# A change to a kernel

A Trainium2 kernel in raw Bass. Each change is traced through the code before it is run; then its result is given, and at the end why.

## The inputs

From the reference program:

~~~python
kernel_name = 'mk_gnn_resnorm_d4_gnn_r32_d0b686'
~~~

The reference program's inputs, by name, type and shape:

~~~text
x: float32 [3125, 256]
src: int32 [50000]
dst: int32 [50000]
edge_attr_3: float32 [50000, 3]
edge_weight: float32 [50000]
L0_gnn_weight: float32 [512, 256]
L0_gnn_bias: float32 [256]
L1_gnn_W: float32 [256, 256]
L1_gnn_a_src: float32 [8, 32]
L1_gnn_a_dst: float32 [8, 32]
L1_gnn_edge_W: float32 [256, 3]
L1_gnn_edge_b: float32 [256]
L1_gnn_bias: float32 [256]
L2_gnn_W_gcn: float32 [256, 64]
L2_gnn_b_gcn: float32 [64]
L2_gnn_g0: float32 [64]
L2_gnn_beta0: float32 [64]
L2_gnn_W1: float32 [64, 256]
L2_gnn_a_src1: float32 [4, 64]
L2_gnn_a_dst1: float32 [4, 64]
L2_gnn_b1: float32 [256]
L2_gnn_g1: float32 [256]
L2_gnn_beta1: float32 [256]
L2_gnn_W2: float32 [256, 256]
L2_gnn_a_src2: float32 [4, 64]
L2_gnn_a_dst2: float32 [4, 64]
L2_gnn_b2: float32 [256]
L2_gnn_g2: float32 [256]
L2_gnn_beta2: float32 [256]
L3_gnn_l0_w1: float32 [256, 256]
L3_gnn_l0_b1: float32 [256]
L3_gnn_l0_g1: float32 [256]
L3_gnn_l0_be1: float32 [256]
L3_gnn_l0_w2: float32 [256, 256]
L3_gnn_l0_b2: float32 [256]
L3_gnn_l0_g2: float32 [256]
L3_gnn_l0_be2: float32 [256]
L3_gnn_l1_w1: float32 [256, 256]
L3_gnn_l1_b1: float32 [256]
L3_gnn_l1_g1: float32 [256]
L3_gnn_l1_be1: float32 [256]
L3_gnn_l1_w2: float32 [256, 256]
L3_gnn_l1_b2: float32 [256]
L3_gnn_l1_g2: float32 [256]
L3_gnn_l1_be2: float32 [256]
L3_gnn_l2_w1: float32 [256, 256]
L3_gnn_l2_b1: float32 [256]
L3_gnn_l2_g1: float32 [256]
L3_gnn_l2_be1: float32 [256]
L3_gnn_l2_w2: float32 [256, 256]
L3_gnn_l2_b2: float32 [256]
~~~

## The kernel

This version passes the check below. Parts that the changes do not touch are left out, as marked.

~~~python
from contextlib import ExitStack
import concourse.bass as bass
from concourse import mybir
P = 128
N = 3125
NT = 25
NP = NT * P
E = 50000
ET = 392
EB, EQ = 4, 98
S = ET + NT - 1
SB, SQ = 4, 104
UN, HU = 16, 8
RS = 96
RING = [0, 1, 2, 3, 4, 7]
CW = 512
NC = 7
# ... lines 18 to 21 left out
CT = 4
HOLD, GRP = 8, 5
NG = NT // GRP
# ... lines 25 to 29 left out
D = 256
GW = 272
DC = D // P
BIG = 1.0e30
# ... lines 34 to 43 left out
NODE_CHUNKS = [(c * 512, min(512, NP - c * 512)) for c in range((NP + 511) // 512)]
# ... lines 45 to 57 left out
def build(nc, a):
    with ExitStack() as ctx:
# ... lines 60 to 67 left out
        cols = shared_sb[:, UN * GW:UN * GW + 2 * NP].rearrange("p (c n) -> p c n", c=2)
# ... lines 69 to 71 left out
        accum = sb("accum", [P, NT, GW])
# ... lines 73 to 82 left out
        alpha = score_sb[:, NT * GW:NT * GW + S * 8].rearrange("p (s h) -> p s h", s=S)
        peak = score_sb[:, NT * GW + S * 8:NT * GW + 2 * S * 8].rearrange("p (s h) -> p s h", s=S)
# ... lines 85 to 96 left out
        reset_f = sb("reset_f", [SQ, SB, P])
        reset_r = sb("reset_r", [SQ, SB, P])
        with_first = sb("with_first", [SQ, SB, P])
        with_last = sb("with_last", [SQ, SB, P])
        carry_ok = sb("carry_ok", [8, S + 1])
        through_f = sb("through_f", [8, S])
        through_r = sb("through_r", [8, S])
# ... lines 104 to 106 left out
        ident = sb("ident", [P, P])
        before = sb("before", [P, P])
# ... lines 109 to 111 left out
        small = sb("small", [P, NT, 8])
        deg = sb("deg", [P, NT, 2])
        weights = sb("weights", [P, 4, GW])
# ... lines 115 to 120 left out
        bnsc = sb("bnsc", [P, 2, 4])
        attr_w = sb("attr_w", [AK, D])
        attr_wb = sb("attr_wb", [AK, D], BF16)
        carry_c = sb("carry_c", [SQ, SB, 8])
# ... lines 125 to 130 left out
        flat_p = score_sb[:, NT * GW + S * 8:NT * GW + 2 * S * 8]
        mixed = flat_p[:, 0:2 * QU * 8 * MIX].rearrange("p (r u w) -> p r u w", r=2, u=QU * 8)
        apart = flat_p[:, 2176:2176 + 2 * QU * P].rearrange("p (h e) -> p h e", h=2)
# ... lines 134 to 140 stand in the diff
        src_b = flat_a[:, 0:152].bitcast(BF16)[:, 0:3 * 4 * NT].rearrange("p (m h t) -> p m h t", m=3, h=4)
        dst_b = flat_a[:, 152:152 + NT * 12].bitcast(BF16).rearrange("p (t m h) -> p t m h", t=NT, m=3)
        src_b8 = flat_a[:, 6400:6400 + 3 * 8 * NT // 2].bitcast(BF16).rearrange("p (m n) -> p m n", m=3)
# ... lines 144 to 155 left out
        ew_g = flat_a[0:SQ, 1024:1536].rearrange("p (b e) -> p b e", b=SB)
        srow_i = flat_c[0:SQ, 2048:2560].rearrange("p (b e) -> p b e", b=SB).bitcast(I32)
        attr_g = flat_c[0:SQ, 2560:4608].rearrange("p (b e) -> p b e", b=SB)
        attr_b = flat_a[0:SQ, 3072:3072 + SB * 6 * P].bitcast(BF16).rearrange("p (b m e) -> p b m e", b=SB, m=3)
# ... lines 160 to 167 stand in the diff
        same_f, same_r = [v[:, :, :].rearrange("p b e -> p (b e)") for v in (reset_f, reset_r)]
        neigh_t = flat_a[:, 0:NT * D].rearrange("p (t c n) -> p t c n", t=NT, c=DC)
        l0 = resid[:, :, :].rearrange("p t d -> p (t d)")
        wide0 = flat_a[:, 2048:2560].bitcast(BF16).rearrange("p (h e) -> p h e", h=2)
# ... lines 172 to 217 left out
        ps = ctx.enter_context(nc.psum_tensor("ps", [P, 8, 512], F32))
# ... lines 219 to 240 left out
        step_mm = sem("step_mm")
# ... lines 242 to 248 left out
        adj_in = [sem(f"adj_in{r}") for r in range(HOLD)]
# ... lines 250 to 252 left out
        def by_layer(name, *counts):
            return [(f"{name}{k}", c) for k, c in enumerate(counts)]
# ... lines 255 to 258 left out
        gin = [(n, 2 * len(NODE_CHUNKS)) for n in ("gin_mm1_0", "gin_mm2_0", "gin_mm1_1", "gin_mm2_1", "gin_mm1_2")]
        norms = [(n, 1) for n in ("gcn", "gat1", "gat2", "gin0a", "gin0b", "gin1a", "gin1b", "gin2a")]
        rooted = [("ln0", NG), ("deg", 1), ("ln1", NG)] + [(n, 1) for n in ("bn_gcn", "bn_gat1", "bn_gat2")] + [("ln2", NC)] + [(n, 1) for n in ("bn_gin0a", "bn_gin0b",
                                   "bn_gin1a", "bn_gin1b", "bn_gin2a")] + [("ln3", NG)]
# ... lines 263 to 271 stand in the diff
                  [(f"{n}{k}", c) for k in (1, 2) for n, c in (("gat_in", NC), ("self_sub", 1), ("gat_out", NG))] + [("elu2", NC)],
                  [("weighted1", 2), ("self_w1", 1), ("weighted2", 2), ("self_w2", 1)], [("apart", S // QU), ("gaps", 3 * (S // HU))], [("x1_back", 16), ("x2_back", 16)], [("step_mask", EB), ("te", 1), ("adj_rows", 1), ("adj_ev", 1), ("keys", 1), ("attr_split", 1), ("pre", 1)], [("te_ps", 1), ("adj_tp", 1), ("steps_ps", 1), ("early_one", 1)],
# ... lines 274 to 279 left out
        for group in shared:
            base, signal = 0, sem("s_" + group[0][0])
# ... lines 282 to 284 left out
        def done(name):
            if name not in stage:
                stage[name] = (sem("s_" + name), 0)
            return stage[name][0]
        def count(name, n):
            return done(name), stage[name][1] + n
# ... lines 291 to 321 left out
        def _(sp):
# ... lines 323 to 365 left out
            for g in range(NG):
# ... lines 367 to 371 left out
                for k in range(NACC):
                    into = flat_a[:, g * GRP * D:(g + 1) * GRP * D] if k == 0 else group_in[g][k - 1]
# ... lines 374 to 441 left out
            def ring_in(into, lap, first, last):
                for j in range(first, last):
                    at = lap * NC * GRP + j
                    n, g = (j % 2, j // 2) if into == "gin" and j < 2 * GRP else (j // GRP, j % GRP)
                    if at >= HOLD:
                        sp.wait_ge(adj_used, at - HOLD + 1)
                    put(ring[into][:, at % HOLD, :, :].rearrange("p c w -> p (c w)"), adj_view[SEQ[n], g], adj_in[at % HOLD])
            def own_rows(k):
                sp.wait_ge(step_mm, RS + k * S + (LAPS - 1) * RS + 3 * HU)
# ... lines 451 to 453 left out
            put(weights[:, 2:4, 0:64], a["L2_gnn_W_gcn"].rearrange("(c p) n -> p c n", p=P), done("ld_gcn"))
            for u in range(NACC):
                sp.wait_ge(moved[u], counts_at[u])
            sp.wait_ge(step_mm, RS + (LAPS - 1) * RS + 3 * HU)
# ... lines 458 to 468 stand in the diff
            own_rows(1)
            score_rows(2)
            own_rows(2)
            sp.wait_ge(step_mm, RS + 2 * S + (LAPS - 1) * RS + 6 * HU)
            put(resid[:, :, :], t_resid.rearrange("(t p) d -> p t d", p=P), done("x2_back"))
            for l in range(3):
                if l == 0:
                    sp.wait_ge(*count("gat_out2", NG))
# ... lines 477 to 479 left out
                else:
                    sp.wait_ge(*count(f"gin_mm2_{l - 1}", 2 * len(NODE_CHUNKS)))
# ... lines 482 to 492 left out
        def _(pool):
# ... lines 494 to 541 left out
            def gathers(g, tab, w, ready, n):
# ... lines 543 to 552 left out
                def into(i, h, first=False):
# ... lines 554 to 583 left out
        def _(pe):
# ... lines 585 to 591 left out
            def tiles_of(first, n):
                pe.load(tn_regs[0:n], tn_i[0:1, bass.ds(first, n)])
                return [pe.snap(r, min_val=0, max_val=NT - 1) for r in tn_regs[0:n]]
# ... lines 595 to 667 left out
            def first_layer_nodes():
# ... lines 669 to 674 left out
                for g in range(NG + 2):
# ... lines 676 to 683 left out
                    if g >= 2:
# ... lines 685 to 689 left out
                        for t in now:
                            pe.wait_ge(*count("node_turn_ev", turn_at["l1", t] + 1))
# ... lines 692 to 704 stand in the diff
                pe.load(tn_regs, tn_i[0:1, bass.ds(first, UN)])
                return [pe.snap(r, min_val=0, max_val=NT - 1) for r in tn_regs]
            def look_up(k, H):
# ... lines 708 to 753 left out
                else:
                    with pe.Fori(0, S // UN // 2) as i:
# ... lines 756 to 786 stand in the diff
                    for b in range(SB):
                        mm = pe.transpose(ps[0:SQ, h, b * P:(b + 1) * P], alpha[:, b * SQ:(b + 1) * SQ, h], ident[:, :])
                    mm.then_inc(done(f"al_t{k}"), 1)
                pe.wait_ge(*count(f"scan_f{k}", 4))
                for b in range(SB):
                    mm = pe.transpose(ps[0:4, 4, b * SQ:(b + 1) * SQ], run_f[:, :, b * P + P - 1], ident[0:SQ, 0:SQ])
                mm.then_inc(done(f"ends{k}"), 1)
                pe.wait_ge(*count(f"scan_r{k}", 4))
                for b in range(SB):
                    mm = pe.transpose(ps[0:4, 7, b * SQ:(b + 1) * SQ], run_max[:, :, b * P], ident[0:SQ, 0:SQ])
                mm.then_inc(done(f"ends{k}"), 1)
                for way, into in enumerate((into_f, into_r)):
                    pe.wait_ge(*count(f"carried{k}", way + 1))
                    for b in range(SB):
                        mm = pe.transpose(ps[0:SQ, 5 + way, b * 8:b * 8 + 4], into[0:4, b * SQ:(b + 1) * SQ], ident[0:4, 0:4])
                    mm.then_inc(done(f"carry_t{k}"), 1)
                for b in range(SB):
                    pe.wait_ge(*count(f"segs_done{k}", b + 1))
# ... lines 805 to 850 left out
            def gin_sum(l, turned):
# ... lines 852 to 893 left out
                for i in range(3, NC):
                    main(i)
                    fold(i - 1)
# ... lines 897 to 909 stand in the diff
            for k in (1, 2):
                pe.wait_ge(*count(f"ld_gat{k}", 16))
                pe.wait_ge(*count(f"folded{k}", 1))
                node_rows(f"gat{k}", (0,) if k == 1 else (2, 3), 64 if k == 1 else P, GW, lambda t: count(f"gat_in{k}", t // CT + 1))
# ... lines 914 to 919 left out
            pe.wait_ge(*count("norm2", NC))
            for l in range(3):
                def turned(t):
                    for u in range(0, CT) if t == 0 else range(t + CT - 1, min(t + CT, NT)):
                        pe.wait_ge(*count(f"gin_h{l - 1}", u // CT + 1))
                        if u >= CT:
                            pe.wait_ge(*count(f"rest_gin{l}", u - CT + 1))
                        for c in range(DC):
                            mm = pe.transpose(ps[:, 4 + u % 4, c * P:c * P + P], accum_t[:, c, u * P:(u + 1) * P], ident[:, :])
                        mm.then_inc(done(f"gint{l - 1}_tp"), 1)
# ... lines 930 to 950 left out
        def _(act):
# ... lines 952 to 996 left out
            def turned(name, p, c, dst, bank=0, tiles=range(NT)):
                for t in tiles:
                    act.wait_ge(*count(name + "_tp", t + 1))
                    act.activation(dst[0:p, 0:c, t * P:(t + 1) * P], ps[0:p, bank + t % 4, 0:c * P].rearrange("p (c n) -> p c n", c=c),
                                   ACT.Copy).then_inc(done(name + "_ev"), 1)
            def root(name):
                act.wait_ge(*count("var_" + name, 1))
                src, dst = roots[name]
                act.activation(dst, src, ACT.Sqrt).then_inc(done("std_" + name), 1)
            def rows_out(name, w, scale=None, tiles=range(NT)):
                for t in tiles:
                    act.wait_ge(*count(name + "_mm", t + 1))
                    act.activation(hrows[:, t, 0:w], ps[:, 4 + t % 4, 0:w], ACT.Copy,
                                   scale=1.0 if scale is None else scale(t)).then_inc(done(name + "_ev"), 1)
# ... lines 1011 to 1030 left out
            def first_indices(g):
                if g > 0:
                    act.wait_ge(step_mm, RS + S * g)
                for h in range(RS // HU):
                    index(g, 0, h)
            def one_hot(g, i, h):
# ... lines 1037 to 1042 left out
                act.activation(onehot[:, pair, :], onehot[:, pair, :], ACT.Relu, bias=ones[:, 0:1], scale=-1.0).then_inc(oh_ready, 1)
            def edge_weights(g, i, h):
                now = bass.ds(RS * i + HU * h, HU)
                now_w = ps[:, 5 + h % 2, 0:HU * 8].rearrange("p (u c) -> p u c", u=HU)
                act.activation(now_w, alpha[:, now, :], ACT.Copy)
                act.activation(around[g][place(g, i, h)][:, :, D:D + 8], alpha[:, now, :], ACT.Copy).then_inc(w_ready, 1)
            def first_one_hots(g):
# ... lines 1050 to 1060 stand in the diff
                act.memzero(flat_a[:, 6080:NT * GW])
                act.wait_ge(*count(f"scan_r{k}", 4))
                act.wait_ge(*count(f"ends{k}", 1))
                act.memzero(flat_a[:, 0:2048])
                act.wait_ge(*count(f"carry_t{k}", 2))
                act.memzero(flat_a[:, 4352:6080])
                act.wait_ge(*count(f"alpha_sub{k}", 1))
                act.activation(alpha[:, 0:SQ, 0:4], alpha[:, 0:SQ, 0:4], ACT.Exp).then_inc(done(f"exp{k}"), 1)
# ... lines 1069 to 1072 left out
                act.wait_ge(*count(f"alpha_sub{k}", 2))
                act.activation(alpha[:, SQ:S, 0:4], alpha[:, SQ:S, 0:4], ACT.Exp).then_inc(done(f"exp{k}"), 1)
                act.wait_ge(*count(f"weighted{k}", 2))
            def prepare(g):
                lap = RS // HU
                def after(i, h, to_index=None):
# ... lines 1079 to 1081 left out
                    edge_weights(g, *at)
                    act.wait_ge(step_mm, RS + S * g + RS * i + HU * h + HU)
# ... lines 1084 to 1093 stand in the diff
                for h in range(lap):
                    tail = h - place(g, LAPS, 0)
# ... lines 1096 to 1098 left out
            def keep_rows(ready, n):
                act.wait_ge(*count(ready, n))
                act.dma_start(t_resid.rearrange("(t p) d -> p t d", p=P), resid[:, :, :]).then_inc(done("kept"), 16)
            def split(name, n, src, p0, rest, p1, ready, ahead=None):
                for t in range(n + 1):
                    if ahead is not None:
                        ahead(t)
                    if t < n:
                        act.wait_ge(*ready(t))
                        act.activation(p0(t), src(t), ACT.Copy).then_inc(done("p0_" + name), 1)
# ... lines 1109 to 1120 stand in the diff
                act.activation(dst, ps[:, n % 4, 0:D].rearrange("p (c n) -> p c n", c=DC), ACT.Copy).then_inc(done("node_turn_ev"), 1)
            def first_layer_nodes():
                for g in range(NG + 2):
# ... lines 1124 to 1126 left out
                    if 1 <= g <= NG:
                        now = slice(GRP * (g - 1), GRP * g)
                        act.wait_ge(*count("var_ln0", g))
                        act.activation(small[:, now, 1], small[:, now, 0], ACT.Sqrt).then_inc(done("std_ln0"), 1)
                    if g >= 2:
# ... lines 1132 to 1138 left out
                        for t in now:
                            n = product_at["l1", t]
                            act.wait_ge(*count("node_mm", n + 1))
                            act.activation(hrows[:, t, 0:GW], ps[:, 4 + n % 4, 0:GW], ACT.Copy).then_inc(done("l1_ev"), 1)
            def normalise(k, n, now):
                act.wait_ge(*count(f"ln{k}", n))
                for t in now:
                    last = act.activation(resid[:, t, :], resid[:, t, :], ACT.Identity, bias=small[:, t, 3:4], scale=small[:, t, 2:3])
                last.then_inc(done(f"norm{k}"), 1)
# ... lines 1148 to 1151 left out
            put_table(0)
            first_indices(0)
# ... lines 1154 to 1178 stand in the diff
                  lambda g: count("carry_ev_gcn", 1))
# ... lines 1180 to 1188 stand in the diff
                    last = act.activation(cols[:, c, n0:n0 + w], cols[:, c, n0:n0 + w], ACT.Identity, bias=bnsc[:, c, 3:4], scale=bnsc[:, c, 0:1])
                last.then_inc(done(f"elu_x{k}"), 1)
            def raised(k, j):
                n0, w = NODE_CHUNKS[j]
# ... lines 1193 to 1200 stand in the diff
                act.wait_ge(*count("kept", 32))
                gat_weights(k)
                prepare(k)
                act.wait_ge(*count(f"self_sub{k}", 1))
                act.activation(small[:, :, 0:4], small[:, :, 0:4], ACT.Exp).then_inc(done(f"self_w{k}"), 1)
# ... lines 1206 to 1226 left out
            def biased(name, dst, bias):
                n = 0
                for n0, w in NODE_CHUNKS:
                    for m in range(DC):
                        act.wait_ge(*count(name, n + 1))
                        act.activation(dst[:, m, n0:n0 + w], ps[:, 4 + n % 4, 0:w], ACT.Identity,
                                       bias=vec(bias, m)).then_inc(done(name + "_ev"), 1)
                        n += 1
            def relu_scaled(name, buf, ready, j):
                n0, w = NODE_CHUNKS[j]
# ... lines 1237 to 1270 left out
        def _(dve):
            chain = [0]
            def link(ins):
                chain[0] += 1
                ins.then_inc(dv, 1)
                dve.wait_ge(dv, chain[0])
# ... lines 1277 to 1432 left out
            def spread(k, now):
                for t in now:
                    last = dve.bn_stats(stats[:, t, 0:6], resid[:, t, :])
                link(last)
                for t in now:
                    last = dve.bn_aggr(mv[:, t, :], stats[:, t, 0:6])
                link(last)
                at = slice(now[0], now[-1] + 1)
                dve.tensor_scalar(small[:, at, 0], mv[:, at, 1], LN_EPS, None, ALU.add).then_inc(done(f"var_ln{k}"), 1)
# ... lines 1442 to 1446 left out
            group = lambda g: range(GRP * g, GRP * g + GRP)
# ... lines 1448 to 1462 left out
            def node_scores(k, H, name):
# ... lines 1464 to 1472 left out
                else:
                    src = node_s[:, :, 0:4].rearrange("p t h -> p h t")
# ... lines 1475 to 1484 left out
            def edge_scores(k, H):
# ... lines 1486 to 1501 left out
                def of_edges(i, q):
# ... lines 1503 to 1518 left out
                    dve.tensor_reduce(alpha[:, now, :], by_head, AX.X, ALU.add).then_inc(done("sc_dv"), 1)
# ... lines 1520 to 1531 left out
                            of_nodes(2 * i + q // 4, q % 4)
# ... lines 1533 to 1577 stand in the diff
                for h in range(4):
                    dve.wait_ge(*count(f"al_t{k}", h + 1))
                    dve.tensor_tensor_scan(run_f[:, h, :], same_f, ps[0:SQ, h, 0:SB * P], -BIG, ALU.add, ALU.max).then_inc(done(f"scan_f{k}"), 1)
# ... lines 1581 to 1594 stand in the diff
                dve.wait_ge(*count(f"scan_r{k}", 4))
                dve.wait_ge(*count(f"carry_t{k}", 1))
                link(dve.tensor_copy(carry_c[:, :, 0:4], ps[0:SQ, 5, 0:8 * SB].rearrange("p (b h) -> p b h", b=SB)[:, :, 0:4]))
# ... lines 1598 to 1601 left out
                dve.wait_ge(*count(f"carry_t{k}", 2))
                link(dve.tensor_copy(carry_c[:, :, 4:8], ps[0:SQ, 6, 0:8 * SB].rearrange("p (b h) -> p b h", b=SB)[:, :, 0:4]))
                for b in range(SB):
                    for h in range(4):
                        last = joined(1, with_last, b, h)
                    last.then_inc(done(f"segs_done{k}"), 1)
                near, far = slice(0, SQ), slice(SQ, S)
                run_of = ps[:, 0:4, 0:S].rearrange("p h s -> p s h")
                dve.wait_ge(*count(f"peak_t{k}", SB))
                link(dve.tensor_tensor(peak[:, near, 0:4], run_of[:, near, :], peak[:, near, 4:8], ALU.max))
                dve.tensor_tensor(alpha[:, near, 0:4], alpha[:, near, 0:4], peak[:, near, 0:4], ALU.subtract).then_inc(done(f"alpha_sub{k}"), 1)
# ... lines 1613 to 1617 left out
            def far_weights(k):
                far = slice(SQ, S)
                dve.wait_ge(*count(f"exp{k}", 2))
                dve.tensor_tensor(alpha[:, far, 4:8], alpha[:, far, 0:4], peak[:, far, 0:4], ALU.mult).then_inc(done(f"weighted{k}"), 1)
            def add_up(g, w, H):
                def prepare(i, h):
# ... lines 1624 to 1630 left out
                    dve.tensor_tensor(v, v, now_w[:, :, 0:H].unsqueeze(3).to_broadcast([P, HU, H, D // H]), ALU.mult).then_inc(msg_ready, 1)
                def add(i, h):
                    step = RS * i + HU * h
                    dve.load(tn_regs, tn_i[0:1, bass.ds(step, HU)])
                    for u in range(HU):
                        at = dve.snap(tn_regs[u], min_val=0, max_val=NT - 1)
                        dve.wait_ge(step_mm, S * g + step + u + RS + 1)
                        dve.wait_ge(step_acc, S * g + step + u + len(RING))
                        bank = ps[:, RING[(HU * h + u) % len(RING)], 0:w]
                        to = accum[:, bass.ds(at, 1), 0:w]
                        dve.tensor_tensor(to, to, bank.unsqueeze(1), ALU.add).then_inc(step_acc, 1)
                lap = RS // HU
# ... lines 1643 to 1648 stand in the diff
                        add(i, h)
                for h in range(lap):
# ... lines 1651 to 1657 left out
            def split(name, n, src, p0, rest, p1, p2):
                for t in range(n + 1):
                    if t < n:
                        dve.wait_ge(*count("p0_" + name, t + 1))
                        dve.tensor_tensor(rest(t), src(t), p0(t), ALU.subtract).then_inc(done("rest_" + name), 1)
                    if t > 0:
                        dve.wait_ge(*count("p1_" + name, t))
                        dve.tensor_tensor(p2(t - 1), rest(t - 1), p1(t - 1), ALU.subtract).then_inc(done("split_" + name), 1)
# ... lines 1666 to 1719 left out
            for g in range(NG):
                now = span(group(g))
                dve.wait_ge(*count("node_turn", turn_at["l1", group(g)[-1]] + 1))
                dve.tensor_tensor(resid[:, now, :], resid[:, now, :], row("L1_gnn_bias").unsqueeze(1).to_broadcast([P, GRP, D]), ALU.add
# ... lines 1724 to 1730 stand in the diff
            dve.wait_ge(*count("kept", 16))
            dve.wait_ge(*count("early_one", 1))
# ... lines 1733 to 1740 left out
            dve.reciprocal(deg[:, :, 1], deg[:, :, 1]).then_inc(done("dinv"), 1)
            dve.wait_ge(*count("x1_back", 16))
            for g in range(NG + 1):
                if g < NG:
                    now = span(group(g))
# ... lines 1746 to 1754 stand in the diff
            dve.wait_ge(adj_used, GRP)
            dve.tensor_reduce(c_gcn, ps[:, 0:2, 0:192].rearrange("p v (m d) -> p v d m", m=3), AX.X, ALU.add).then_inc(done("carry_ev_gcn"), 1)
# ... lines 1757 to 1775 left out
            for k in (1, 2):
# ... lines 1777 to 1804 left out
                def below(j):
                    n0, w = NODE_CHUNKS[j]
                    dve.wait_ge(*count(f"elu_x{k}", j + 1))
                    dve.tensor_scalar(accum_t[:, :, n0:n0 + w], cols[:, :, n0:n0 + w], -1.0, None, ALU.min).then_inc(done(f"elu_neg{k}"), 1)
                def joined(j):
                    n0, w = NODE_CHUNKS[j]
                    dve.wait_ge(*count(f"elu_exp{k}", j + 1))
                    dve.scalar_tensor_tensor(cols[:, :, n0:n0 + w], cols[:, :, n0:n0 + w], -1.0, accum_t[:, :, n0:n0 + w], ALU.max, ALU.add
                                             ).then_inc(done("gat_in2" if k == 1 else "elu2"), 1)
# ... lines 1814 to 1861 left out
def kernel(**inputs):
# ... lines 1863 to 1867 left out
    def tiles(x, fill, n):
# ... lines 1869 to 1871 left out
    src, dst = v["src"].astype(np.int32), v["dst"].astype(np.int32)
# ... lines 1873 to 1903 left out
~~~

## The check

Each version is built for the chip and then run in the instruction-level simulator with its race detector on. The run must end, and the outputs must be finite and agree with the reference within bounds. A version can fail by a data race, a semaphore race, a deadlock, NaN or inf, wrong values, a read of memory that it has not written, or a refusal by the build. The simulator fills memory that was never written with NaN and refuses most reads of bytes that still belong to an earlier tile.

## Change 1, to the kernel above

~~~diff
--- before.py
+++ after.py
@@ -134,7 +134,6 @@
         hot_t = flat_o[:, 0:2 * QU * P].rearrange("p (h e) -> p h e", h=2)
         hot_k = flat_s[:, 1024:1024 + 2 * QU * P].bitcast(BF16).rearrange("p (h n e) -> p h n e", h=2, n=2)
         enc = accum[:, 0:16, 0:D]
-        segs = accum[0:SQ, :, :].rearrange("p t w -> p (t w)")[:, 0:8 * SB * P].rearrange("p (h b e) -> p h b e", h=8, b=SB)
         flat_a = accum[:, :, :].rearrange("p t w -> p (t w)")
         flat_h = score_sb[:, 0:NT * GW]
         wide = flat_a[:, 16 * GW:16 * GW + UN * P].bitcast(BF16).rearrange("p (q n e) -> p q n e", q=UN // QU, n=2)
@@ -160,8 +159,8 @@
         mask_t = flat_c[0:EQ, 4608:4608 + EB * S].rearrange("p (b s) -> p b s", b=EB)
         tmp = flat_a[:, 0:2048]
         first_keys, last_keys = flat_o[0:8, 1024:1024 + S], flat_o[0:8, 1440:1440 + S]
-        carry, carry2 = flat_a[0:8, 4352:4352 + S + 2], flat_a[0:8, 4800:4800 + S]
         edge_keys = flat_c[0:SQ, 6272:6272 + 2 * SB * 8].rearrange("p (n b e) -> p n b e", n=2, b=SB)
+        run_8 = flat_a[0:SQ, 0:8 * SB * P].rearrange("p (h e) -> p h e", h=8)
         run_f, run_max = [flat_a[0:SQ, j * 2048:(j + 1) * 2048].rearrange("p (h e) -> p h e", h=4) for j in range(2)]
         carried_f, carried_r = flat_a[0:8, 4352:4352 + S + 2], flat_a[0:8, 5216:5216 + S + 2]
         into_f, into_r = flat_a[0:8, 4800:4800 + S], flat_a[0:8, 5664:5664 + S]
@@ -263,9 +262,9 @@
         shared = [runs("_tp", *turns), runs("_ev", *turns), runs("_mm", *products), runs("_ev", *products),
                   gin, runs("_ev", *gin), [("var_" + n, c) for n, c in rooted], [("std_" + n, c) for n, c in rooted],
                   [("bnsc_" + n, c) for n, c in norms],
-                  by_layer("al_t", 8, 4, 4), by_layer("scan_f", 8, 4, 4), by_layer("scan_r", 8, 4, 4), by_layer("peak_t", 8, 4, 4),
-                  by_layer("peak_ev", 8, 1, 1), by_layer("ends", 2, 2, 2), by_layer("carried", 2, 2, 2), by_layer("carry_t", 2, 2, 2),
-                  by_layer("segs_done", 1, 4, 4), by_layer("lrelu", 1, 1, 1), by_layer("alpha_sub", 1, 2, 2), by_layer("exp", 1, 2, 2),
+                  by_layer("al_t", 8, 4, 4), by_layer("scan_f", 8, 4, 4), by_layer("scan_r", 8, 4, 4), by_layer("peak_t", 4, 4, 4),
+                  [(f"peak_ev{k}", 1) for k in (1, 2)], by_layer("ends", 2, 2, 2), by_layer("carried", 2, 2, 2), by_layer("carry_t", 2, 2, 2),
+                  by_layer("segs_done", 4, 4, 4), by_layer("lrelu", 1, 1, 1), by_layer("alpha_sub", 2, 2, 2), by_layer("exp", 3, 2, 2),
                   by_layer("scores", 1, 1, 1), by_layer("ln", NG, NG, NC, NG), by_layer("gin_z", NC, NC, NC), by_layer("gin_h", NC, NC), by_layer("norm", NG, NG, NC, NG),
                   [(f"elu_neg{k}", NC) for k in (1, 2)], [(f"elu_exp{k}", NC) for k in (1, 2)], [(f"elu_x{k}", NC) for k in (1, 2)],
                   [(f"elu_bias{k}", 1) for k in (1, 2)],
@@ -458,11 +457,11 @@
             put(resid[:, :, :], t_resid.rearrange("(t p) d -> p t d", p=P), done("x1_back"))
             for u in range(NACC):
                 sp.wait_ge(gath[u], counts_at[NACC + u] + 16 * GU * (S // (NACC * GU)))
-            sp.wait_ge(*count("norm1", 1))
-            ring_in("gcn", 0, 0, 3)
+            sp.wait_ge(step_mm, RS + S)
+            ring_in("gcn", 0, 0, HOLD)
             sp.wait_ge(*count("gcn_ev", NT))
             put(weights[0:64, 0, 0:D], a["L2_gnn_W1"], done("ld_gat1"))
-            ring_in("gcn", 0, 3, NC * GRP)
+            ring_in("gcn", 0, HOLD, NC * GRP)
             score_rows(1)
             sp.wait_ge(*count("gcn_mm", NT))
             put(weights[:, 2:4, 0:D], a["L2_gnn_W2"].rearrange("(c p) n -> p c n", p=P), done("ld_gat2"))
@@ -692,13 +691,13 @@
                             product("l1", t, [(cols[:, c, t * P:(t + 1) * P], weights[:, c, 0:GW]) for c in range(DC)])
                 pe.wait_ge(*count("l1_ev", NT))
             first_layer_nodes()
-            def node_rows(name, chunks, p, w, ready, tiles=range(NT)):
+            def node_rows(name, chunks, p, w, ready, tiles=range(NT), src=lambda j, t: cols[:, j, t * P:(t + 1) * P]):
                 for t in tiles:
                     pe.wait_ge(*ready(t))
                     if t >= 4:
                         pe.wait_ge(*count(name + "_ev", t - 3))
                     for j, c in enumerate(chunks):
-                        mm = pe.matmul(ps[:, 4 + t % 4, 0:w], cols[0:p, j, t * P:(t + 1) * P], weights[0:p, c, 0:w],
+                        mm = pe.matmul(ps[:, 4 + t % 4, 0:w], src(j, t)[0:p], weights[0:p, c, 0:w],
                                        start=(j == 0), stop=(j == len(chunks) - 1))
                     mm.then_inc(done(name + "_mm"), 1)
             def tiles_at(first):
@@ -756,31 +755,33 @@
                         for half in range(2):
                             sixteen_steps(2 * i + half, half)
                 pe.wait_ge(*count("dst_used", 4 * (S // UN) * (k + 1) + 2))
-            def max_segments(k, H):
-                pe.wait_ge(*count(f"lrelu{k}", 1))
-                for h in range(H):
+            def max_of_layer1_runs():
+                pe.wait_ge(*count("lrelu0", 1))
+                for h in range(8):
                     if h >= 4:
-                        pe.wait_ge(*count(f"scan_f{k}", h - 3))
+                        pe.wait_ge(*count("scan_f0", h - 3))
                     for b in range(SB):
                         mm = pe.transpose(ps[0:SQ, h % 4, b * P:(b + 1) * P], alpha[:, b * SQ:(b + 1) * SQ, h], ident[:, :])
-                    mm.then_inc(done(f"al_t{k}"), 1)
-                for way, at in (("f", P - 1), ("r", 0)):
-                    pe.wait_ge(*count(f"scan_{way}{k}", H))
+                    mm.then_inc(done("al_t0"), 1)
+                pe.wait_ge(*count("scan_f0", 8))
+                for b in range(SB):
+                    mm = pe.transpose(ps[0:8, 4, b * SQ:(b + 1) * SQ], run_8[:, :, b * P + P - 1], ident[0:SQ, 0:SQ])
+                mm.then_inc(done("ends0"), 1)
+                pe.wait_ge(*count("scan_r0", 8))
+                for b in range(SB):
+                    mm = pe.transpose(ps[0:8, 7, b * SQ:(b + 1) * SQ], run_8[:, :, b * P], ident[0:SQ, 0:SQ])
+                mm.then_inc(done("ends0"), 1)
+                for way, into in enumerate((into_f, into_r)):
+                    pe.wait_ge(*count("carried0", way + 1))
                     for b in range(SB):
-                        mm = pe.transpose(ps[0:H, 4, b * SQ:(b + 1) * SQ], segs[:, 0:H, b, at], ident[0:SQ, 0:SQ])
-                    mm.then_inc(done(f"ends{k}"), 1)
-                    pe.wait_ge(*count(f"carried{k}", 1 if way == "f" else 2))
-                    for b in range(SB):
-                        mm = pe.transpose(ps[0:SQ, 5, b * 8:b * 8 + H], carry2[0:H, b * SQ:(b + 1) * SQ], ident[0:H, 0:H])
-                    mm.then_inc(done(f"carry_t{k}"), 1)
-                pe.wait_ge(*count(f"segs_done{k}", 1))
-                for h in range(H):
-                    if h >= 4:
-                        pe.wait_ge(*count(f"peak_ev{k}", h - 3))
-                    for b in range(SB):
-                        mm = pe.transpose(ps[:, h % 4, b * SQ:(b + 1) * SQ], segs[:, h, b, :], ident[0:SQ, 0:SQ])
-                    mm.then_inc(done(f"peak_t{k}"), 1)
-                pe.wait_ge(*count(f"peak_ev{k}", H))
+                        mm = pe.transpose(ps[0:SQ, 5 + way, b * 8:b * 8 + 8], into[:, b * SQ:(b + 1) * SQ], ident[0:8, 0:8])
+                    mm.then_inc(done("carry_t0"), 1)
+                for b in range(SB):
+                    pe.wait_ge(*count("segs_done0", b + 1))
+                    for h in range(8):
+                        mm = pe.transpose(ps[:, h, b * SQ:(b + 1) * SQ], run_8[:, h, b * P:(b + 1) * P], ident[0:SQ, 0:SQ])
+                    mm.then_inc(done("peak_t0"), 1)
+                pe.wait_ge(*count("alpha_sub0", 2))
             def max_of_runs(k):
                 pe.wait_ge(*count(f"lrelu{k}", 1))
                 for h in range(4):
@@ -897,13 +898,13 @@
                 fold(NC - 1)
             pe.wait_ge(*count("ld_attrw", 16))
             look_up(0, 8)
-            max_segments(0, 8)
+            max_of_layer1_runs()
             add_up(0, D + 9)
             pe.wait_ge(*count("ld_gcn", 16))
             for g in range(NG):
                 now = range(GRP * g, GRP * g + GRP)
                 turn("x2", D, lambda t, c: resid[:, t, c * P:c * P + P], 0, lambda t: count("norm1", t // GRP + 1), now)
-                node_rows("gcn", (2, 3), P, 64, lambda t: count("x2_ev", t + 1), now)
+                node_rows("gcn", (2, 3), P, 64, lambda t: count("x2_ev", t + 1), now, lambda j, t: neigh_t[:, t, j, :])
             pe.wait_ge(*count("gcn_ev", NT))
             gcn_sum()
             turn("gcnt", 64, lambda t, c: accum[:, t, 0:64], 4, lambda t: count("gcn_out", max(NC - 1, SEQ.index(t // CT) + 1)))
@@ -1050,11 +1051,23 @@
                 act.wait_ge(*count("dst_mm", 4 * (S // UN) * (g + 1) + 2))
                 for h in range(2):
                     one_hot(g, 0, h)
-            def clear_sums(k, H):
-                act.wait_ge(*count(f"lrelu{k}", 1))
+            def layer1_weights():
+                act.wait_ge(*count("lrelu0", 1))
                 act.wait_ge(*count("adj_zero", 16 * NT))
-                act.memzero(flat_a[:, H * SB * P:4352])
-                act.memzero(flat_a[:, 5216:NT * GW])
+                act.memzero(flat_a[:, 4096:4352])
+                act.memzero(flat_a[:, 6080:NT * GW])
+                act.wait_ge(*count("carry_t0", 2))
+                act.memzero(flat_a[:, 4352:6080])
+                act.wait_ge(*count("kept", 16))
+                act.wait_ge(*count("alpha_sub0", 1))
+                act.activation(alpha[:, 0:SQ, :], alpha[:, 0:SQ, :], ACT.Exp).then_inc(done("exp0"), 1)
+                act.wait_ge(*count("exp0", 1))
+                act.memzero(flat_a[:, 2048:4096]).then_inc(done("exp0"), 1)
+                act.wait_ge(*count("alpha_sub0", 2))
+                for h in range(2):
+                    edge_weights(0, 0, h)
+                act.activation(alpha[:, SQ:S, :], alpha[:, SQ:S, :], ACT.Exp).then_inc(done("exp0"), 1)
+                act.wait_ge(*count("exp0", 3))
             def gat_weights(k):
                 act.wait_ge(*count(f"lrelu{k}", 1))
                 act.memzero(flat_a[:, 4096:4352])
@@ -1084,10 +1097,6 @@
                     one_hot(g, *at)
                     if to_index is not None:
                         index(g, *to_index)
-                if g == 0:
-                    act.wait_ge(*count("kept", 16))
-                    for h in range(2):
-                        edge_weights(0, 0, h)
                 with act.Fori(0, LAPS - 1) as i:
                     for h in range(lap):
                         after(i, h, (i + 1, h))
@@ -1109,12 +1118,6 @@
                     if t > 0:
                         act.wait_ge(*count("rest_" + name, t))
                         act.activation(p1(t - 1), rest(t - 1), ACT.Copy).then_inc(done("p1_" + name), 1)
-            def weights_of(k, H):
-                for h in range(H):
-                    act.wait_ge(*count(f"peak_t{k}", h + 1))
-                    act.activation(peak[:, :, h], ps[:, h % 4, 0:S], ACT.Copy).then_inc(done(f"peak_ev{k}"), 1)
-                act.wait_ge(*count(f"alpha_sub{k}", 1))
-                act.activation(alpha[:, :, 0:H], alpha[:, :, 0:H], ACT.Exp).then_inc(done(f"exp{k}"), 1)
             def turned_tile(kind, t, dst):
                 n = turn_at[kind, t]
                 act.wait_ge(*count("node_turn", n + 1))
@@ -1154,25 +1157,27 @@
             keep_rows("l1_biased", NG)
             encoded()
             first_one_hots(0)
-            clear_sums(0, 8)
-            weights_of(0, 8)
-            act.wait_ge(*count("exp0", 1))
+            layer1_weights()
             prepare(0)
             root("deg")
-            for g in range(NG + 1):
-                if g < NG:
-                    now = slice(GRP * g, GRP * g + GRP)
-                    act.wait_ge(*count("var_ln1", g + 1))
-                    act.activation(small[:, now, 1], small[:, now, 0], ACT.Sqrt).then_inc(done("std_ln1"), 1)
-                if g == 0:
-                    act.wait_ge(*count("dinv", 1))
-                if g > 0:
-                    now = range(GRP * g - GRP, GRP * g)
-                    normalise(1, g, now)
-                    turned("x2", P, 2, cols, tiles=now)
-                    rows_out("gcn", 64, lambda t: deg[:, t, 1:2], now)
+            five = lambda g: slice(GRP * g, GRP * g + GRP)
+            tiles_of = lambda g: range(GRP * g, GRP * g + GRP)
+            def rooted_five(g):
+                act.wait_ge(*count("var_ln1", g + 1))
+                act.activation(small[:, five(g), 1], small[:, five(g), 0], ACT.Sqrt).then_inc(done("std_ln1"), 1)
+            rooted_five(0)
+            act.wait_ge(*count("dinv", 1))
+            normalise(1, 1, tiles_of(0))
+            for g in range(NG):
+                if g + 1 < NG:
+                    rooted_five(g + 1)
+                for t in tiles_of(g):
+                    act.wait_ge(*count("x2_tp", t + 1))
+                    act.activation(neigh_t[:, t, :, :], ps[:, t % 4, 0:D].rearrange("p (c n) -> p c n", c=DC), ACT.Copy).then_inc(done("x2_ev"), 1)
+                if g + 1 < NG:
+                    normalise(1, g + 2, tiles_of(g + 1))
+                rows_out("gcn", 64, lambda t: deg[:, t, 1:2], tiles_of(g))
             keep_rows("norm1", NG)
-            five = lambda g: slice(GRP * g, GRP * g + GRP)
             split("gcn", 5, lambda g: hrows[:, five(g), 0:64], lambda g: h_gcn[:, five(g), 0, :], lambda g: rest_gcn[:, five(g), :],
                   lambda g: h_gcn[:, five(g), 1, :], lambda g: count("gcn_ev", GRP * (g + 1)))
             split("cgcn", 1, lambda g: c_gcn[0:EQ, 1, :], lambda g: cb_gcn[:, 0, :], lambda g: crest_gcn, lambda g: cb_gcn[:, 1, :],
@@ -1180,9 +1185,13 @@
             turned("gcnt", 64, 1, cols, 4)
             root("bn_gcn")
             act.wait_ge(*count("bnsc_gcn", 1))
-            for n0, w in NODE_CHUNKS:
-                act.activation(cols[0:64, 0, n0:n0 + w], cols[0:64, 0, n0:n0 + w], ACT.Identity, bias=bnsc[0:64, 0, 1:2],
-                               scale=bnsc[0:64, 0, 0:1]).then_inc(done("gat_in1"), 1)
+            for j in range(NC + 1):
+                if j < NC:
+                    n0, w = NODE_CHUNKS[j]
+                    act.activation(cols[0:64, 0, n0:n0 + w], cols[0:64, 0, n0:n0 + w], ACT.Identity, bias=bnsc[0:64, 0, 1:2],
+                                   scale=bnsc[0:64, 0, 0:1]).then_inc(done("gat_in1"), 1)
+                if j > 0:
+                    rows_out("gat1", GW, tiles=range(CT * j - CT, min(CT * j, NT)))
             def shifted(k, j):
                 n0, w = NODE_CHUNKS[j]
                 for c in range(DC):
@@ -1193,8 +1202,6 @@
                 act.wait_ge(*count(f"elu_neg{k}", j + 1))
                 act.activation(accum_t[:, :, n0:n0 + w], accum_t[:, :, n0:n0 + w], ACT.Exp, bias=ones[:, 0:1]).then_inc(done(f"elu_exp{k}"), 1)
             for k in (1, 2):
-                if k == 1:
-                    rows_out("gat1", GW)
                 put_table(k)
                 first_indices(k)
                 first_one_hots(k)
@@ -1533,45 +1540,46 @@
                 dve.wait_ge(*count("src_used", 4 * (S // UN) * (k + 1) + 2))
                 dve.wait_ge(*count("dst_used", 4 * (S // UN) * (k + 1) + 2))
                 dve.wait_ge(*count("sc_dv", 2 + S // QU * (k + 1)))
-            def softmax(k, H):
-                al = alpha[:, :, 0:H]
-                dve.scalar_tensor_tensor(al, al, 0.2, al, ALU.mult, ALU.max).then_inc(done(f"lrelu{k}"), 1)
-                dve.wait_ge(*count(f"lrelu{k}", 1))
-                for h in range(H):
-                    dve.wait_ge(*count(f"al_t{k}", h + 1))
-                    for b in range(SB):
-                        last = dve.tensor_tensor_scan(segs[:, h, b, :], reset_f[:, b, :], ps[0:SQ, h % 4, b * P:(b + 1) * P], -BIG, ALU.add, ALU.max)
-                    last.then_inc(done(f"scan_f{k}"), 1)
-                dve.wait_ge(*count(f"scan_f{k}", H))
-                for way in (0, 1):
-                    dve.wait_ge(*count(f"ends{k}", way + 1))
-                    if way == 0:
-                        link(dve.memset(carry[:, 0:1], -BIG))
-                        link(dve.tensor_tensor_scan(carry[0:H, 1:S + 1], through_f[0:H, :], ps[0:H, 4, 0:S], -BIG, ALU.add, ALU.max))
-                        dve.tensor_tensor(carry2[0:H, :], carry[0:H, 0:S], carry_ok[0:H, 0:S], ALU.add).then_inc(done(f"carried{k}"), 1)
-                    else:
-                        link(dve.memset(carry[:, S:S + 1], -BIG))
-                        link(dve.tensor_tensor_scan(carry[0:H, S - 1::-1], through_r[0:H, ::-1], ps[0:H, 4, S - 1::-1], -BIG, ALU.add, ALU.max))
-                        dve.tensor_tensor(carry2[0:H, :], carry[0:H, 1:S + 1], carry_ok[0:H, 1:S + 1], ALU.add).then_inc(done(f"carried{k}"), 1)
-                    dve.wait_ge(*count(f"carry_t{k}", way + 1))
-                    link(dve.tensor_copy(carry_c[:, :, 0:H], ps[0:SQ, 5, 0:8 * SB].rearrange("p (b h) -> p b h", b=SB)[:, :, 0:H]))
-                    same = with_first if way == 0 else with_last
-                    for h in range(H):
-                        for b in range(SB):
-                            last = dve.scalar_tensor_tensor(segs[:, h, b, :], same[:, b, :], carry_c[:, b, h:h + 1], segs[:, h, b, :], ALU.add, ALU.max)
-                    if way == 1:
-                        last.then_inc(done(f"segs_done{k}"), 1)
-                        break
-                    link(last)
-                    for h in range(H):
-                        for b in range(SB):
-                            last = dve.tensor_tensor_scan(segs[:, h, b, ::-1], reset_r[:, b, ::-1], segs[:, h, b, ::-1], -BIG, ALU.add, ALU.max)
-                    last.then_inc(done(f"scan_r{k}"), H)
-                    dve.wait_ge(*count(f"scan_r{k}", H))
-                dve.wait_ge(*count(f"peak_ev{k}", H))
-                dve.tensor_tensor(al, al, peak[:, :, 0:H], ALU.subtract).then_inc(done(f"alpha_sub{k}"), 1)
-                link(dve.memset(flat_a[:, 0:H * SB * P], 0.0))
-                link(dve.memset(flat_a[:, 4352:5216], 0.0))
+            def carries_of(k, H):
+                dve.memset(carried_f[:, 0:1], -BIG)
+                link(dve.memset(carried_r[:, S:S + 1], -BIG))
+                dve.wait_ge(*count(f"ends{k}", 1))
+                link(dve.tensor_tensor_scan(carried_f[0:H, 1:S + 1], through_f[0:H, :], ps[0:H, 4, 0:S], -BIG, ALU.add, ALU.max))
+                dve.tensor_tensor(into_f[0:H, :], carried_f[0:H, 0:S], carry_ok[0:H, 0:S], ALU.add).then_inc(done(f"carried{k}"), 1)
+                dve.wait_ge(*count(f"ends{k}", 2))
+                link(dve.tensor_tensor_scan(carried_r[0:H, S - 1::-1], through_r[0:H, ::-1], ps[0:H, 7, S - 1::-1], -BIG, ALU.add, ALU.max))
+                dve.tensor_tensor(into_r[0:H, :], carried_r[0:H, 1:S + 1], carry_ok[0:H, 1:S + 1], ALU.add).then_inc(done(f"carried{k}"), 1)
+            def layer1_softmax():
+                dve.scalar_tensor_tensor(alpha[:, :, :], alpha[:, :, :], 0.2, alpha[:, :, :], ALU.mult, ALU.max).then_inc(done("lrelu0"), 1)
+                for h in range(8):
+                    dve.wait_ge(*count("al_t0", h + 1))
+                    dve.tensor_tensor_scan(run_8[:, h, :], same_f, ps[0:SQ, h % 4, 0:SB * P], -BIG, ALU.add, ALU.max).then_inc(done("scan_f0"), 1)
+                dve.wait_ge(*count("scan_f0", 8))
+                dve.wait_ge(*count("ends0", 1))
+                for h in range(8):
+                    dve.tensor_tensor_scan(run_8[:, h, ::-1], same_r[:, ::-1], run_8[:, h, ::-1], -BIG, ALU.add, ALU.max).then_inc(done("scan_r0"), 1)
+                carries_of(0, 8)
+                def joined(same, b, h, carry):
+                    return dve.scalar_tensor_tensor(run_8[:, h, b * P:(b + 1) * P], same[:, b, :], carry, run_8[:, h, b * P:(b + 1) * P], ALU.add, ALU.max)
+                def carries_in(way):
+                    dve.wait_ge(*count("carry_t0", way + 1))
+                    link(dve.tensor_copy(carry_c[:, :, :], ps[0:SQ, 5 + way, 0:8 * SB].rearrange("p (b h) -> p b h", b=SB)))
+                dve.wait_ge(*count("scan_r0", 8))
+                carries_in(0)
+                for b in range(SB):
+                    for h in range(8):
+                        last = joined(with_first, b, h, carry_c[:, b, h:h + 1])
+                link(last)
+                carries_in(1)
+                for b in range(SB):
+                    for h in range(8):
+                        last = joined(with_last, b, h, carry_c[:, b, h:h + 1])
+                    last.then_inc(done("segs_done0"), 1)
+                near, far = slice(0, SQ), slice(SQ, S)
+                run_of = ps[:, 0:8, 0:S].rearrange("p h s -> p s h")
+                dve.wait_ge(*count("peak_t0", SB))
+                dve.tensor_tensor(alpha[:, near, :], alpha[:, near, :], run_of[:, near, :], ALU.subtract).then_inc(done("alpha_sub0"), 1)
+                dve.tensor_tensor(alpha[:, far, :], alpha[:, far, :], run_of[:, far, :], ALU.subtract).then_inc(done("alpha_sub0"), 1)
             def gat_softmax(k):
                 al = alpha[:, :, 0:4]
                 dve.scalar_tensor_tensor(al, al, 0.2, al, ALU.mult, ALU.max).then_inc(done(f"lrelu{k}"), 1)
@@ -1581,14 +1589,7 @@
                 for h in range(4):
                     dve.wait_ge(*count(f"scan_f{k}", h + 1))
                     dve.tensor_tensor_scan(run_max[:, h, ::-1], same_r[:, ::-1], run_f[:, h, ::-1], -BIG, ALU.add, ALU.max).then_inc(done(f"scan_r{k}"), 1)
-                dve.memset(carried_f[:, 0:1], -BIG)
-                link(dve.memset(carried_r[:, S:S + 1], -BIG))
-                dve.wait_ge(*count(f"ends{k}", 1))
-                link(dve.tensor_tensor_scan(carried_f[0:4, 1:S + 1], through_f[0:4, :], ps[0:4, 4, 0:S], -BIG, ALU.add, ALU.max))
-                dve.tensor_tensor(into_f[0:4, :], carried_f[0:4, 0:S], carry_ok[0:4, 0:S], ALU.add).then_inc(done(f"carried{k}"), 1)
-                dve.wait_ge(*count(f"ends{k}", 2))
-                link(dve.tensor_tensor_scan(carried_r[0:4, S - 1::-1], through_r[0:4, ::-1], ps[0:4, 7, S - 1::-1], -BIG, ALU.add, ALU.max))
-                dve.tensor_tensor(into_r[0:4, :], carried_r[0:4, 1:S + 1], carry_ok[0:4, 1:S + 1], ALU.add).then_inc(done(f"carried{k}"), 1)
+                carries_of(k, 4)
                 def joined(way, same, b, h):
                     return dve.scalar_tensor_tensor(run_max[:, h, b * P:(b + 1) * P], same[:, b, :], carry_c[:, b, 4 * way + h:4 * way + h + 1],
                                                     run_max[:, h, b * P:(b + 1) * P], ALU.add, ALU.max)
@@ -1643,6 +1644,9 @@
                 prepare(0, 0)
                 if g > 0:
                     far_weights(g)
+                else:
+                    link(dve.memset(flat_a[:, 0:2048], 0.0))
+                    dve.wait_ge(*count("exp0", 2))
                 with dve.Fori(0, LAPS - 1) as i:
                     for h in range(lap):
                         prepare(i + (h + 1) // lap, (h + 1) % lap)
@@ -1724,7 +1728,7 @@
                                   ).then_inc(done("l1_biased"), 1)
             node_scores(0, 8, "l1_ev")
             edge_scores(0, 8)
-            softmax(0, 8)
+            layer1_softmax()
             for h in range(2):
                 dve.wait_ge(hot_kept[h], 16 * (S // QU // 2) + 16)
             link(dve.memset(shared_sb[:, :].rearrange("p (u w) -> p u w", w=GW)[:, :, D + 8:D + 9], 1.0))
@@ -1746,9 +1750,10 @@
                     of_head = accum[:, now, 0:D].rearrange("p t (h d) -> p t h d", h=8)
                     link(dve.tensor_tensor(of_head, of_head, heads(peak_n[:, now, :], 8, 32), ALU.mult))
                     link(dve.tensor_tensor(resid[:, now, :], resid[:, now, :], accum[:, now, 0:D], ALU.add))
-                    spread(1, group(g))
                 if g > 0:
                     centred(1, g, group(g - 1))
+                if g < NG:
+                    spread(1, group(g))
             five = lambda g: slice(GRP * g, GRP * g + GRP)
             split("gcn", 5, lambda g: hrows[:, five(g), 0:64], lambda g: h_gcn[:, five(g), 0, :], lambda g: rest_gcn[:, five(g), :],
                   lambda g: h_gcn[:, five(g), 1, :], lambda g: h_gcn[:, five(g), 2, :])
~~~

### Trace

1. Hunks in order.
- `segs`, `carry`, `carry2` go. `run_8` is added over `flat_a[0:104, 0:4096]`.
- Counts: `peak_t0` 8→4, `peak_ev0` dropped, `segs_done0` 1→4, `alpha_sub0` 1→2, `exp0` 1→3.
- SP: `ring_in("gcn", 0, 0, HOLD)` now follows `step_mm >= RS + S`, not `norm1` 1. The rest follows `gcn_ev`.
- PE: `node_rows` takes `src`; `max_of_layer1_runs` replaces `max_segments`, using banks 0–7; gcn reads `neigh_t`.
- ACT: `layer1_weights` replaces `clear_sums`/`weights_of`; edge weights of `h` 0 and 1 leave `prepare`; the x2/gcn loop is reordered and writes `neigh_t`; gat1 rows interleave with `gat_in1`.
- DVE: `carries_of`, `layer1_softmax`, a memset in `add_up(0)`, and `centred` before `spread`.

2. Semaphore counts. `al_t0`, `scan_f0` and `scan_r0` each get one increment per head, 8. `ends0`, `carried0`, `carry_t0` get 2. `segs_done0` and `peak_t0` get one per b, 4. `alpha_sub0` gets 2. `exp0` gets near Exp, the memzero of 2048:4096, and far Exp: 3. These match the table, so the bases for layers 1 and 2 hold. `peak_ev1` and `peak_ev2` keep 1 each.

3. Scan phase. For h=0..3 PE fills bank h; h=4 waits `scan_f0` 1, h=7 waits 4, so each bank is read before reuse. DVE writes `run_8[:, h, :]` with `same_f` flattened over 512 elements. Does PE's read of column `b * P + P - 1` race with the reverse scan in place? DVE has `dve.wait_ge(*count("ends0", 1))` before the first reverse scan, and PE makes `ends0` only after `scan_f0` 8. Ordered, without a cycle.

4. Carries. `carries_of(0, 8)` reads bank 4 after `ends0` 1 and bank 7 after `ends0` 2; PE issues the second after `scan_r0` 8, already issued by DVE. PE then waits `carried0` 1 and 2, which DVE gives without waiting on `carry_t0`. No deadlock. Shapes: `into` [8,104] with `ident[0:8, 0:8]` gives [104,8] at columns b*8; the copy reads 32 columns. `carry_c` holds 8 columns, so way 1 overwrites way 0: `link(last)` stands between, so the joins have finished.

5. Values. The backward ends are taken before the forward carry is joined. A row's first run then sends its own maximum backward, and a forward contribution still reaches every later row through `through_f`. Taking the maximum of both carries over masks `with_first` and `with_last` gives the whole run's maximum. No value is lost.

6. Peak transposes take banks 0–7. Banks 4 and 7 were read before `carried0` 2, banks 5 and 6 by the two copies before `segs_done0` 1, banks 0–3 by `scan_f0` 8. DVE reads `ps[:, 0:8, 0:S]` after `peak_t0` 4: a single PSUM tensor input, which the Trainium skill's PSUM page allows. PE waits `alpha_sub0` 2 before the add-up, and ACT waits the same before `edge_weights` writes banks 5 and 6; RING avoids both. No collision.

7. Clearing `flat_a` (6800 words). ACT: 4096:4352 and 6080:6800 after `lrelu0`; 4352:6080 after `carry_t0` 2, when `into_f` and `into_r` have been read; 2048:4096 after `alpha_sub0` 1, which follows `peak_t0` 4. DVE: 0:2048 in `add_up`. Together 0:6800 without a gap. The first `add` follows `exp0` 2, whose increment sits on the last memzero of a FIFO engine. Closed.

8. `carried_r` and `into_r` at 5216:6080 are now written by DVE with no `adj_zero` wait in the printed lines, while ACT's clearing waits for it. Could a zeroing DMA still read there? `wide` covers 4352:6400 and `src_b8` starts at 6400. The source of the zeros is in lines left out, so no fault can be shown; a small doubt remains.

9. Moved edge weights. They read `alpha[:, 0:16]` after `exp0` 1, and `kept` 16 is still waited first. The far Exp follows and `exp0` 3 gates `prepare(0)`. DVE's `prepare(0, 0)` needs `w_ready`, which ACT issues without needing DVE beyond `alpha_sub0` 2. No cycle.

10. `neigh_t` lies over `accum` with pitch 256 against 272. Does writing tile t destroy sums not yet read? Tile 4 is 1024:1280, touching accum tiles 3 and 4; tile 9 is 2304:2560, tiles 8 and 9; tile 24 is 6144:6400, tiles 22 and 23. Only tiles up to t are touched. The write follows `x2_tp`, then `norm1` g+1, then `ln1`, after DVE has used group g of `accum`. Closed. `gcn_out` rewrites accum only after PE's `gcn_ev` NT.

11. LayerNorm loop. DVE g=0: var 1; ACT std 1; DVE g=1: `centred` gives ln1 1, then var 2. ACT normalises group 0, roots group 1, evacuates x2 tiles 0–4, waits ln1 2 (DVE g=2, on std 2), then evacuates gcn rows. PE's tile 4 of gcn waits `gcn_ev` 1, which needs only gcn tile 0. Last: `rooted_five(4)` runs in ACT's g=3, before `normalise(1, 5, ...)`, and DVE's g=5 centres on std 5. No cycle.

12. Ring prefetch. `step_mm` RS+S = 512 marks the last layer-1 step: DVE waits up to `S * g + step + u + RS + 1`. The gathered rows have then been multiplied and consumed. x2 no longer enters `cols`, which is a natural reason for slots 3–7 having waited on `gcn_ev`. `at < HOLD` needs no `adj_used`; entry 8 needs `adj_used` 1, from `gcn_sum` after `gcn_ev`. The ring's addresses are left out. For the adjacency in DRAM, the writers are unseen.

13. gat1. ACT writes chunks 0 and 1, then evacuates tiles 0–3; tile 24 comes at j=7. PE's tile 4 needs `gat_in1` 2 and `gat1_ev` 1, both available. PE reads chunk j−1 while ACT changes another chunk. The same 25 `gat1_ev` and 7 `gat_in1` increments remain.

14. Weighing: no printed line yields a fault. The riskiest new access is the `neigh_t` write over `accum`, closed by `x2_tp` resting on `norm1` and `ln1`. The remaining doubts are the unseen ring placement and the `adj_zero` source. The forecast is a pass.

Verdict before the run: it passes the check (chance of passing: 81 in 100).

### Result

The version passed the check.

## Why change 1 passed

A near version failed with a data race:

~~~text
PsumBankConflict: PSUM bank conflict (core 0): Activation WRITE(ps) and the earlier DVE READ(ps) both use PSUM bank 5, partitions 0-31, and nothing orders them: the earlier instruction is DVE instruction #1956 and engine Activation is only synchronized with DVE instructions through #1955.
Prior Instruction I-22148 : DVE TensorTensor out=[dt.float32@score_sb_set+7632:[[13456, 128], [1, 2496]]] in=[dt.float32@score_sb_set+7632:[[13456, 128], [1, 2496]], dt.float32@ps_set+104:[[4096, 128], [1, 312], [512, 8]]] op=AluOpType.subtract  update:S[s_alpha_sub0]++1
[cut]
~~~

From that version to this one:

~~~diff
--- before.py
+++ after.py
@@ -1063,8 +1063,8 @@
                 act.activation(alpha[:, 0:SQ, :], alpha[:, 0:SQ, :], ACT.Exp).then_inc(done("exp0"), 1)
                 act.wait_ge(*count("exp0", 1))
+                act.memzero(flat_a[:, 2048:4096]).then_inc(done("exp0"), 1)
+                act.wait_ge(*count("alpha_sub0", 2))
                 for h in range(2):
                     edge_weights(0, 0, h)
-                act.memzero(flat_a[:, 2048:4096]).then_inc(done("exp0"), 1)
-                act.wait_ge(*count("alpha_sub0", 2))
                 act.activation(alpha[:, SQ:S, :], alpha[:, SQ:S, :], ACT.Exp).then_inc(done("exp0"), 1)
                 act.wait_ge(*count("exp0", 3))
~~~

The riskiest place is PSUM banks 5 and 6. The change makes the run maxima stay in PSUM: `run_of = ps[:, 0:8, 0:S]` spans all eight banks, and two DVE subtracts read it, first `near`, then `far`, each adding 1 to `alpha_sub0`. ACT's `edge_weights(0, 0, h)` writes `ps[:, 5 + h % 2, 0:HU * 8]`, that is, banks 5 and 6. It may start only when the second subtract has finished reading.

The line that keeps this right is `act.wait_ge(*count("alpha_sub0", 2))`, placed before the `edge_weights` loop. In the near version the loop stood after only `alpha_sub0` 1 and `exp0` 1, so ACT knew of the near subtract but not of the far one. The message shows this: the prior DVE TensorTensor reads `[512, 8]` banks with 312 steps (416 − 104 = S − SQ), starts at `ps_set+104`, and carries `update:S[s_alpha_sub0]++1`; ACT is synchronized with DVE only through the instruction before it. The conflict is on bank 5.

The rule is in the Trainium skill's PSUM page: two engines on one bank and quadrant at once collide, at whatever address, so semaphores must guard by bank. Of the two lines moved ahead of the loop, the wait removes the conflict.

The trace in hindsight. The forecast was right. Step 6 decided it: "ACT waits the same before `edge_weights` writes banks 5 and 6", which is exactly the order the near version lacked. The final weighing named the `neigh_t` write as the riskiest access, though the near run broke at the PSUM banks.

Step 10 holds: 6144/272 is 22.6 and 6399/272 is 23.5, so "tile 24 is 6144:6400, tiles 22 and 23" is right, and "Only tiles up to t are touched" follows from the smaller pitch. 

Step 8 (`adj_zero`), step 12 (ring addresses, the adjacency's writers) and, for `ln1` inside `centred`, steps 10 and 11 rested on left-out lines; the pass settles these doubts for the simulator, not for the chip.

To carry over. When a change leaves results in PSUM for a consumer that spans several banks in more than one instruction, check that any other engine's write into one of those banks waits for the last of those reads that touches that bank, not the first.
